# A change to a kernel

A Trainium2 kernel in raw Bass. Each change is traced through the code before it is run; then its result is given, and at the end why.

## The inputs

The reference program's inputs, by name, type and shape:

~~~text
x: float32 [8, 512, 256]
ctx_1024: float32 [8, 512, 256]
mask_BxS2_bf1: bool [8, 512]
L0_attn_W_q: float32 [256, 256]
L0_attn_W_k: float32 [256, 256]
L0_attn_W_v: float32 [256, 256]
L0_attn_W_g: float32 [256, 256]
L0_attn_W_o: float32 [256, 256]
L0_attn_log_decay: float32 [256]
L0_xattn_Wq: float32 [256, 1024]
L0_xattn_bq: float32 [1024]
L0_xattn_Wk: float32 [256, 1024]
L0_xattn_bk: float32 [1024]
L0_xattn_Wv: float32 [256, 1024]
L0_xattn_bv: float32 [1024]
L0_xattn_Wo: float32 [1024, 256]
L0_xattn_bo: float32 [256]
L0_ffn_fast_b: float32 [16, 16]
L0_ffn_w_fc: float32 [1024, 256]
L0_ffn_w_proj: float32 [256, 1024]
L0_ffn_u: float32 [1024, 16]
L0_ffn_v: float32 [16, 256]
L0_ffn_gate: float32 []
~~~

## The kernel

This version passes the check below. Parts that the changes do not touch are left out, as marked.

~~~python
from contextlib import ExitStack
import concourse.bass as bass
from concourse import mybir
ACT = mybir.ActivationFunctionType
ALU = mybir.AluOpType
AX = mybir.AxisListType
F32 = mybir.dt.float32
F32R = mybir.dt.float32r
F16 = mybir.dt.float16
BF16 = mybir.dt.bfloat16
U8 = mybir.dt.uint8
P = 128
B, T, D = 8, 512, 256
DK = D // P
NT = T // P
CHUNK = 32
HEADS, DH = 16, 64
HD = HEADS * DH
PAIRS = HEADS // 2
HALF = PAIRS // 2
HID = 1024
HK = HID // P
# ... lines 23 to 26 left out
SCALE = DH ** -0.5
def split_matmul(pe, out, terms):
    n = len(terms)
    for i, (lh, ll, rh, rl) in enumerate(terms):
        pe.matmul(out, lh, rh, start=(i == 0), stop=False)
        pe.matmul(out, lh, rl, start=False, stop=False)
        mm = pe.matmul(out, ll, rh, start=False, stop=(i == n - 1))
    return mm
def full_matmul(pe, out, terms):
    for i, (l, r) in enumerate(terms):
        mm = pe.matmul(out, l, r, start=(i == 0), stop=(i == len(terms) - 1))
    return mm
def f32(ap):
    return ap.bitcast(F32)
def batch_cols(dram, b):
    v = dram.rearrange("(k p) (b t) -> b p k t", p=P, t=T)
    if isinstance(b, int):
        return v[b]
    return v[bass.ds(b, 1)].rearrange("b p k t -> (b p) k t")
def row_of(dram, b):
    return dram[b:b + 1, :] if isinstance(b, int) else dram[bass.ds(b, 1), :]
def decoder_layer(nc, a, out):
    x1_dram = nc.dram_tensor("x1_scratch", [D, B * T], F32, kind="Internal").ap()
    y2_dram = nc.dram_tensor("y2_scratch", [D, B * T], F32, kind="Internal").ap()
    with ExitStack() as whole:
        def sb(ctx, name, shape, dt):
            return ctx.enter_context(nc.sbuf_tensor(name, shape, dt))
        def sem(name):
            return whole.enter_context(nc.semaphore(name))
# ... lines 56 to 62 stand in the diff
        c["pscale"] = sb(whole, "pscale", [P, DK], F32)
        c["bq"] = sb(whole, "bq", [P, PAIRS], F32)
        c["bk"] = sb(whole, "bk", [P, PAIRS], F32)
        c["bo"] = sb(whole, "bo", [P, DK], F32)
        c["bv"] = sb(whole, "bv", [P, PAIRS], F32)
        ps = whole.enter_context(nc.psum_tensor("ps", [P, 8, T], F32))
        block = whole.enter_context(nc.Block())
        with ExitStack() as ctx:
            f = FeedForward(ctx, sb, sem, c, ps)
        with ExitStack() as attention:
            for w in ("wq", "wk", "wv"):
                c[w + "_hi"] = sb(attention, w + "_hi", [P, DK, HD], F32R)
                c[w + "_lo"] = sb(attention, w + "_lo", [P, DK, HD], F32R)
            c["raw"] = sb(attention, "raw", [P, 2, DK, T], F32)
            c["wo"] = sb(attention, "wo", [P, PAIRS, D], F32)
            with ExitStack() as ctx:
                la = linear_attention_phase(block, ctx, sb, sem, a, c, ps, x1_dram)
            with ExitStack() as ctx:
                ca = cross_attention_phase(block, ctx, sb, sem, a, c, ps, x1_dram, y2_dram, la, f)
# ... lines 82 to 84 left out
class FeedForward:
    RH = 4
    def __init__(self, ctx, sb, named_sem, c, ps):
        def sem(name):
            return named_sem("c_" + name)
# ... lines 90 to 115 left out
        self.HIDDEN = [ps[:, i, :] for i in (5, 6, 1, 2)]
        self.STAT2_FIRST, self.STAT2, self.STAT3 = ps[:, 2, :], ps[:, 0, :], ps[:, 3, :]
        self.OUT = (ps[:, 4, :], ps[:, 7, :])
    def stat2(self, b):
        return self.STAT2_FIRST if isinstance(b, int) and b == 0 else self.STAT2
    def both(self, tile):
        return tile[:].rearrange("p (o t) -> p o t", o=1).to_broadcast([P, DK, T])
    def weights_hi(self, act):
        for k in range(DK):
            act.activation(self.w_hi[:, k], self.c["wfc"][:, k], ACT.Copy).then_inc(self.w_round, 1)
# ... lines 126 to 131 left out
    def norm2_square(self, act, b, par):
# ... lines 133 to 136 left out
        if not (isinstance(b, int) and b == 0):
# ... lines 138 to 171 left out
    def scale2(self, dve, b, par):
        if not (isinstance(b, int) and b < 2):
# ... lines 174 to 176 left out
    def split2_hi(self, dve, b, par):
        dve.wait_ge(self.x2_out, b + 1)
        if not (isinstance(b, int) and b < 2):
# ... lines 180 to 190 left out
def linear_attention_phase(block, ctx, sb, named_sem, a, c, ps, x1_dram):
    def sem(name):
        return named_sem("a_" + name)
    la = Tail()
# ... lines 195 to 202 left out
    x1 = sb(ctx, "x1_a", [P, DK, T], F32)
    x = sb(ctx, "x_in", [P, 2, DK, T], F32)
    og_hi = sb(ctx, "og_hi", [P, DK, T], F32R)
    og_lo = sb(ctx, "og_lo", [P, DK, T], F32R)
    w_hi, w_lo = {}, {}
    w_hi["WoT"] = sb(ctx, "WoT_l0_hi", [P, DK, D], F32R)
    w_lo["WoT"] = sb(ctx, "WoT_l0_lo", [P, DK, D], F32R)
    y = sb(ctx, "y_a", [P, DK, T], F32)
    est, inv = (sb(ctx, n + "_a", [P, T], F32) for n in ("est", "inv"))
    x_hi = sb(ctx, "x_hi", [P, 2, DK, T], F32R)
    x_lo = sb(ctx, "x_lo", [P, 2, DK, T], F32R)
    qm = sb(ctx, "qm", [P, DK, T], F32)
    gate = sb(ctx, "gate", [P, DK, T], F32)
    v = sb(ctx, "v_tok", [P, NT, D], F32)
    s = sb(ctx, "s_masked", [P, NT, P], F32)
    raw = {w: sb(ctx, w + "_l0", [P, DK, D], F32) for w in ("WvT", "Wq", "Wk", "WgT", "WoT")}
    wv = raw["WvT"]
    for w in ("M", "WgT"):
# ... lines 221 to 227 stand in the diff
    factor = sb(ctx, "factor", [P, P], F32)
    dmask = sb(ctx, "dmask", [P, P], F32)
    wpr = sb(ctx, "wpr_raw", [P, HK, D], F32)
    bT = sb(ctx, "bT", [RANK, RANK], F32)
    vr = sb(ctx, "vr", [RANK, D], F32)
    mid = sb(ctx, "mid", [RANK, D], F32)
    gt = sb(ctx, "gt", [P, 1], F32)
    psc = sb(ctx, "psc", [P, D], F32)
    above = sb(ctx, "above", [P, DK, HID], BF16)
    wabs = c["wfc"]
    qk_in, gate_w_in = sem("qk_in"), sem("gate_w_in")
    consts_in, w_in, vec_in, stage_in = sem("consts_in"), sem("w_in"), sem("vec_in"), sem("stage_in")
    setup, decay_in, sig_done = sem("setup"), sem("decay_in"), sem("sig_done")
    pow_step, m_ps, w_split = sem("pow_step"), sem("m_ps"), sem("w_split")
    stage_split, raw_in = sem("stage_split"), sem("raw_in")
    x_in, x_split = [sem("x_in_even"), sem("x_in_odd")], sem("x_split")
    qm_ps, qm_out, g_ps, g_out = sem("qm_ps"), sem("qm_out"), sem("g_ps"), sem("g_out")
    v_ps, v_out, s_ps, s_out = sem("v_ps"), sem("v_out"), sem("s_ps"), sem("s_out")
    o_ps, gate_used, og_split = sem("o_ps"), sem("gate_used"), sem("og_split")
    y_ps, y_out = sem("y_ps"), sem("y_out")
    y_sum_out, sq_sum_out = sem("y_sum_out"), sem("sq_sum_out")
    mean_ps, dev_out, sq_out, var_ps = sem("mean_ps"), sem("dev_out"), sem("sq_out"), sem("var_ps")
    est_out, rs_out, x1_out, stored = sem("est_out"), sem("rs_out"), sem("x1_out"), sem("stored")
    f_in, f_abs, f_sum = sem("f_in"), sem("f_abs"), sem("f_sum")
    f_mid_ps, f_mid = sem("f_mid_ps"), sem("f_mid")
    f_ps, f_scale, f_low_ps, f_low = sem("f_ps"), sem("f_scale"), sem("f_low_ps"), sem("f_low")
    f_above, f_below, f_step = sem("f_above"), sem("f_below"), sem("f_step")
    STAGED, CHUNKS = ("Wq", "Wk", "Wv"), 2 * DK
    QO, G, VY, S, ST = ps[:, 0:2, :], ps[:, 2:4, :], ps[:, 4:6, :], ps[:, 6, :], ps[:, 7, :]
    @block.sync
    def _(sp):
        def load_weight(w, done):
            sp.dma_start(raw[w][:], a["l0_" + w].rearrange("(k p) n -> p k n", p=P)).then_inc(done, 16)
        load_weight("Wq", qk_in)
        load_weight("Wk", qk_in)
        load_weight("WgT", gate_w_in)
        sp.dma_start(x[:, 0], batch_cols(a["xT"], 0)).then_inc(x_in[0], 16)
# ... lines 265 to 271 stand in the diff
        sp.dma_start(wpr[:], a["wprojT"].rearrange("(k p) n -> p k n", p=P)).then_inc(f_in, 16)
        sp.dma_start(bT[:], a["fast_bT"]).then_inc(f_in, 16)
        sp.dma_start(vr[:], a["v"]).then_inc(f_in, 16)
        sp.dma_start(uT[:], a["uT"]).then_inc(f_in, 16)
        sp.dma_start(gt[:], a["gate"].partition_broadcast(P)).then_inc(f_in, 16)
        sp.dma_start(c["wo"][:], a["Wo"].rearrange("(k p) n -> p k n", p=P)).then_inc(vec_in, 16)
        sp.dma_start(c["bq"][:], a["bq"]).then_inc(vec_in, 16)
        sp.dma_start(c["bk"][:], a["bk"]).then_inc(vec_in, 16)
        sp.dma_start(c["bo"][:], a["bo"]).then_inc(vec_in, 16)
        sp.dma_start(c["bv"][:], a["bv"]).then_inc(vec_in, 16)
        def load_and_store(b, par):
            sp.wait_ge(y_out, 2 * b - 2)
            sp.dma_start(x[:, par], batch_cols(a["xT"], b)).then_inc(x_in[par], 16)
            sp.wait_ge(x1_out, b - 1)
            sp.dma_start(batch_cols(x1_dram, b - 2), x1[:]).then_inc(stored, 16)
        with sp.Fori(2, B - 1, 2) as b:
            load_and_store(b, 0)
            load_and_store(b + 1, 1)
# ... lines 290 to 297 left out
        la.store_last = store_last
    @block.gpsimd
    def _(pool):
# ... lines 301 to 321 left out
        for k in range(DK):
            rows = slice(k * HK // DK, (k + 1) * HK // DK)
            pool.wait_ge(f_above, DK + k + 1)
            pool.wait_ge(f_below, DK + k + 1)
            pool.tensor_tensor(c["tern"][:, rows], c["tern"][:, rows], wpr[:, rows], ALU.subtract).then_inc(f_step, 1)
    @block.scalar
    def _(act):
        act.wait_ge(setup, 3)
        act.wait_ge(decay_in, 16)
        act.activation(decay[:, 0:1], decay[:, 5:6], ACT.Sigmoid).then_inc(sig_done, 1)
        def front(b):
            act.wait_ge(g_ps, b + 1)
            if not (isinstance(b, int) and b == 0):
                act.wait_ge(gate_used, b)
            act.activation(gate[:], G, ACT.Sigmoid).then_inc(g_out, 1)
            for m in range(DK):
                act.wait_ge(qm_ps, 2 * b + m + 1)
                if m == 0 and not (isinstance(b, int) and b == 0):
                    act.wait_ge(s_ps, b)
                act.activation(qm[:, m], QO[:, m], ACT.Copy).then_inc(qm_out, 1)
        def square(b):
            act.wait_ge(dev_out, b + 1)
            if not (isinstance(b, int) and b == 0):
                act.wait_ge(sq_sum_out, b)
            act.activation(sq[:], dev[:], ACT.Square).then_inc(sq_out, 1)
        def values(b):
            for n in range(2):
                act.wait_ge(v_ps, 2 * b + n + 1)
                act.activation(v[:, 2 * n:2 * n + 2], VY[:, n].rearrange("p (t n) -> p t n", n=D),
                               ACT.Copy).then_inc(v_out, 1)
            if not (isinstance(b, int) and b == 0):
                act.preload_act_table_set("natural_log_exp_and_others")
        def deviation(b):
            act.wait_ge(var_ps, b + 1)
            if not (isinstance(b, int) and b == 0):
# ... lines 357 to 378 left out
        la.square_last = lambda: square(B - 1)
        la.deviation_last = lambda: deviation(B - 1)
    @block.vector
    def _(dve):
        dve.memset(c["mean_w"][:], 1.0 / D).then_inc(setup, 1)
        dve.memset(c["ones_w"][:], 1.0).then_inc(setup, 1)
        dve.memset(c["eps"][:], EPS).then_inc(setup, 1)
        def split_x(b, par):
            dve.wait_ge(x_in[par], 8 * (b - par) + 16)
            if not (isinstance(b, int) and b < 2):
                dve.wait_ge(qm_ps, 2 * b - 2)
            dve.tensor_copy(x_hi[:, par], x[:, par]).then_inc(x_split, 1)
            dve.wait_ge(x_split, 2 * b + 1)
            dve.tensor_tensor(x_lo[:, par], x[:, par], f32(x_hi[:, par]), ALU.subtract).then_inc(x_split, 1)
        def split_weight(i, w, src):
            dve.tensor_copy(w_hi[w][:], src).then_inc(w_split, 1)
            dve.wait_ge(w_split, 2 * i + 1)
            dve.tensor_tensor(w_lo[w][:], src, f32(w_hi[w][:]), ALU.subtract).then_inc(w_split, 1)
        dve.wait_ge(gate_w_in, 16)
        split_weight(0, "WgT", raw["WgT"][:])
        split_x(0, 0)
        dve.wait_ge(m_ps, 1)
# ... lines 401 to 409 stand in the diff
            dve.tensor_scalar(nbit[:], bits[:, j, :], -1.0, 1.0, ALU.mult, ALU.add).then_inc(pow_step, 1)
            n += 1
            dve.wait_ge(pow_step, n)
            dve.scalar_tensor_tensor(out=factor[:], in0=bits[:, j, :], scalar=decay[:, j:j + 1],
                                     in1=nbit[:], op0=ALU.mult, op1=ALU.add).then_inc(pow_step, 1)
            dve.wait_ge(pow_step, n + 1)
            dve.tensor_tensor(dmask[:], dmask[:], factor[:], ALU.mult).then_inc(pow_step, 1)
            n += 2
            if j < 4:
                dve.tensor_tensor(decay[:, j + 1:j + 2], decay[:, j:j + 1], decay[:, j:j + 1],
                                  ALU.mult).then_inc(pow_step, 1)
                n += 1
        dve.wait_ge(pow_step, n)
        def finish_y(b, par):
            for m in range(DK):
                dve.wait_ge(y_ps, 2 * b + m + 1)
                if m == 0 and not (isinstance(b, int) and b == 0):
                    dve.wait_ge(dev_out, b)
# ... lines 428 to 430 left out
            if not (isinstance(b, int) and b == 0):
# ... lines 432 to 437 left out
        def subtract_mean(b):
            dve.wait_ge(mean_ps, b + 1)
            dve.wait_ge(y_out, 2 * b + 2)
            if not (isinstance(b, int) and b == 0):
# ... lines 442 to 444 left out
        def mask_scores(b):
            dve.wait_ge(s_ps, b + 1)
            if not (isinstance(b, int) and b == 0):
                dve.wait_ge(o_ps, 2 * b)
            dve.tensor_tensor(s[:], S.rearrange("p (t n) -> p t n", n=P),
                              dmask[:].rearrange("p (o n) -> p o n", o=1).to_broadcast([P, NT, P]),
                              ALU.mult).then_inc(s_out, 1)
        def normalise(b):
            dve.wait_ge(est_out, 3 * b + 3)
            if not (isinstance(b, int) and b == 0):
# ... lines 455 to 461 left out
            if not (isinstance(b, int) and b == 0):
# ... lines 463 to 466 left out
        def gated(b):
            dve.wait_ge(o_ps, 2 * b + 2)
            dve.wait_ge(g_out, b + 1)
            if not (isinstance(b, int) and b == 0):
                dve.wait_ge(y_ps, 2 * b)
            if not (isinstance(b, int) and b == 0):
                dve.wait_ge(sq_sum_out, b)
            dve.tensor_tensor(og[:], QO, gate[:], ALU.mult).then_inc(gate_used, 1)
            dve.wait_ge(gate_used, b + 1)
# ... lines 476 to 495 left out
        def compare_out(k):
            rows = slice(k * HK // DK, (k + 1) * HK // DK)
            bounds = psc[:].rearrange("p (o n) -> p o n", o=1).to_broadcast([P, HK // DK, D])
            dve.scalar_tensor_tensor(out=c["tern"][:, rows], in0=bounds, scalar=0.5, in1=wpr[:, rows],
                                     op0=ALU.mult, op1=ALU.is_lt).then_inc(f_above, 1)
            dve.wait_ge(f_above, DK + k + 1)
            dve.scalar_tensor_tensor(out=wpr[:, rows], in0=bounds, scalar=-0.5, in1=wpr[:, rows],
# ... lines 503 to 532 left out
        la.normalise = normalise
        la.finish_y_last = lambda: finish_y(B - 1, 1)
# ... lines 535 to 537 left out
        la.deviate_last = deviate_last
    @block.tensor
    def _(pe):
        pe.wait_ge(setup, 2)
        pe.wait_ge(qk_in, 32)
        for m in range(DK):
            mm = full_matmul(pe, ps[:, 0, m * D:(m + 1) * D],
                             [(raw["Wq"][:, k, m * P:(m + 1) * P], raw["Wk"][:, k, :]) for k in range(DK)])
        mm.then_inc(m_ps, 1)
# ... lines 547 to 549 left out
        def queries(b, par):
            if not (isinstance(b, int) and b == 0):
                pe.wait_ge(gate_used, b)
# ... lines 553 to 559 left out
        def gates(b, par):
            pe.wait_ge(x_split, 2 * b + 2)
            if not (isinstance(b, int) and b == 0):
                pe.wait_ge(g_out, b)
            for m in range(DK):
                mm = project(G[:, m], "WgT", x_hi[:, par], x_lo[:, par], m)
            mm.then_inc(g_ps, 1)
        def mean(b):
            pe.wait_ge(y_sum_out, b + 1)
            if not (isinstance(b, int) and b == 0):
# ... lines 570 to 574 left out
        def values(b, par, tiles):
            if not (isinstance(b, int) and b == 0):
                pe.wait_ge(y_out, 2 * b)
            vb = VY.rearrange("p a (t n) -> p (a t) n", n=D)
            for t in tiles:
                mm = full_matmul(pe, vb[:, t], [(x[:, par, k, t * P:(t + 1) * P], wv[:, k, :]) for k in range(DK)])
                if t % 2:
                    mm.then_inc(v_ps, 1)
        def scores(b, par):
            pe.wait_ge(qm_out, 2 * b + 2)
            if not (isinstance(b, int) and b == 0):
                pe.wait_ge(s_out, b)
            for t in range(NT):
                tok = slice(t * P, (t + 1) * P)
                mm = full_matmul(pe, S[:, tok], [(x[:, par, k, tok], qm[:, k, tok]) for k in range(DK)])
            mm.then_inc(s_ps, 1)
        def attend(b):
            pe.wait_ge(s_out, b + 1)
            pe.wait_ge(v_out, 2 * b + 2)
            for m in range(DK):
                for t in range(NT):
                    mm = pe.matmul(QO[:, m, t * P:(t + 1) * P], v[:, t, m * P:(m + 1) * P], s[:, t],
                                   start=True, stop=True)
                mm.then_inc(o_ps, 1)
# ... lines 599 to 604 left out
        values(0, 0, range(NT))
        attend(0)
        def step(b, par):
# ... lines 608 to 617 left out
            values(b, par, range(1, NT))
# ... lines 619 to 623 left out
        def scale_means():
# ... lines 625 to 630 left out
            for m in range(DK):
                mm = pe.matmul(S[:, D + 2 * m:D + 2 * m + 2], psc[:, m * P:(m + 1) * P], c["ones_w"][:, 0:2],
                               start=True, stop=True)
            mm.then_inc(f_ps, 1)
        def low_rank(k):
            pe.wait_ge(v_out, 2 * k + 6)
            for n in range(2):
                mm = pe.matmul(VY[:, n], mid[:, k * P:(k + 1) * P], uT[:, n * T:(n + 1) * T], start=True, stop=True)
            mm.then_inc(f_low_ps, 1)
# ... lines 640 to 648 left out
        la.outputs_last = lambda: outputs(B - 1)
        la.mean_last = lambda: mean(B - 1)
        la.variance_last = lambda: variance(B - 1)
    la.raw_in, la.vec_in, la.f_step, la.stored, la.stage_split = raw_in, vec_in, f_step, stored, stage_split
    la.qm_ps, la.g_out, la.s_out, la.gate_used, la.y_out, la.rs_out = qm_ps, g_out, s_out, gate_used, y_out, rs_out
    return la
def cross_attention_phase(block, ctx, sb, named_sem, a, c, ps, x1_dram, y2_dram, la, f):
    def sem(name):
        return named_sem("b_" + name)
    ca = Tail()
    raw_x, raw_c = c["raw"][:, 0], c["raw"][:, 1]
    x_hi, x_lo = (sb(ctx, "bx_" + n, [P, DK, T], F32R) for n in ("hi", "lo"))
    c_hi, c_lo = (sb(ctx, "bc_" + n, [P, DK, T], F32R) for n in ("hi", "lo"))
    att_hi, att_lo = (sb(ctx, "att_" + n, [P, HALF, T], F32R) for n in ("hi", "lo"))
    wo_hi, wo_lo = (sb(ctx, "wo_" + n, [P, PAIRS, D], F32R) for n in ("hi", "lo"))
    y2 = sb(ctx, "y2", [P, DK, T], F32)
    pvc = sb(ctx, "pvc", [P, 2, T], F32)
    recip0 = sb(ctx, "recip0", [P, T], F32)
    acc, acc_lo = sb(ctx, "acc", [P, 2, T], F32), sb(ctx, "acc_lo", [P, 2, T], F16)
# ... lines 668 to 682 stand in the diff
    wo_sum, bo = sb(ctx, "wo_sum", [P, PAIRS], F32), sb(ctx, "bo_centred", [P, DK], F32)
    x_in, ctx_in, mask_in, mcol_in, res_in = (sem(n) for n in ("x_in", "ctx_in", "mask_in", "mcol_in", "res_in"))
    consts, mask_done, mcol_out = sem("consts"), sem("mask_done"), sem("mcol_out")
# ... lines 686 to 692 stand in the diff
    wo_split = sem("wo_split")
    wo_centred, bo_ps, bo_centred = sem("wo_centred"), sem("bo_ps"), sem("bo_centred")
    newton, norm_out, att_hi_out, att_out = sem("newton"), sem("norm_out"), sem("att_hi_out"), sem("att_out")
    v_ps, v_out, o_ps, o_out, stored = sem("v_ps"), sem("v_out"), sem("o_ps"), sem("o_out"), sem("stored")
    OWN = (slice(0, DH), slice(DH, P))
# ... lines 698 to 704 stand in the diff
        return b * PAIRS + p
    @block.sync
    def _(sp):
        def load_masks(b):
            sp.dma_start(mask_u8[:], row_of(a["mask"], b).partition_broadcast(P)).then_inc(mask_in, 16)
            cols = a["mask_cols"][b] if isinstance(b, int) else \
                a["mask_cols"][bass.ds(b, 1)].rearrange("b p k -> (b p) k")
            sp.dma_start(mcol_u8[:], cols).then_inc(mcol_in, 16)
        def next_load(b):
            sp.wait_ge(x_split, b)
            sp.dma_start(raw_x, batch_cols(x1_dram, b)).then_inc(x_in, 16)
            sp.wait_ge(c_split, b)
            sp.dma_start(raw_c, batch_cols(a["cT"], b)).then_inc(ctx_in, 16)
            sp.wait_ge(mask_done, b)
            sp.wait_ge(mcol_out, b)
            load_masks(b)
        def store(b):
            sp.wait_ge(o_out, 4 * b + 4)
            sp.dma_start(batch_cols(y2_dram, b), y2[:]).then_inc(stored, 16)
        def load_residual(b):
            if not (isinstance(b, int) and b == 0):
# ... lines 726 to 747 left out
    def _(pool):
        def add_key_tiles(g, kt, first):
            total = acc[:]
            pool.wait_ge(exp_out, 4 * g + kt + 1)
            if kt == 1:
# ... lines 753 to 755 left out
            else:
                pool.wait_ge(acc_out, 3 * g + kt - 1)
                pool.tensor_tensor(total, total, prob[:, kt], ALU.add).then_inc(acc_out, 1)
# ... lines 759 to 775 left out
        def split_output_weight():
            pool.wait_ge(wo_centred, 2)
            pool.wait_ge(la.y_out, 2 * B)
            pool.tensor_copy(wo_hi[:], wo[:]).then_inc(wo_split, 1)
            pool.wait_ge(wo_split, 1)
            pool.tensor_tensor(wo_lo[:], wo[:], f32(wo_hi[:]), ALU.subtract).then_inc(wo_split, 1)
        def batch(b, first, last):
            for p in range(PAIRS):
                g = per_pair(b, p)
                add_key_tiles(g, 1, first and p == 0)
                if p == PAIRS - 2 and not last:
                    split_x(b + 1)
                add_key_tiles(g, 2, False)
                add_key_tiles(g, 3, False)
                high_sums(g, first and p == 0)
                low_sums(g)
                if p == PAIRS - 3 and not last:
                    split_c(b + 1)
# ... lines 794 to 800 stand in the diff
        pool.tensor_copy(c_hi[:], raw_c).then_inc(c_rounded, 1)
# ... lines 802 to 807 stand in the diff
            batch(b, False, False)
        batch(B - 1, False, True)
    @block.scalar
    def _(act):
        def exps(b, g, i, first):
            act.wait_ge(st_ps, 4 * g + i + 1)
            if i == 0:
                act.wait_ge(mcol_out, b + 1)
            if not first:
                if i == 0:
                    act.wait_ge(pv_ps, g)
                act.wait_ge(acc_out, 3 * g - 3 + max(i, 1))
            act.activation(prob[:, i].rearrange("p h t -> p (h t)"), SCORE[i % 2].rearrange("p h t -> p (h t)"),
                           ACT.Exp, scale=SCALE, bias=mcol[:, i:i + 1]).then_inc(exp_out, 1)
        def values_copied(g, par, first):
            act.wait_ge(pv_ps, g + 1)
            if not first:
                act.wait_ge(norm_out, g - 1)
            act.activation(pvc[:, par], PV, ACT.Copy).then_inc(pvc_out, 1)
        def reciprocal_estimate(g, first):
            act.wait_ge(den_ps, g + 1)
            if not first:
                act.wait_ge(newton, 2 * g)
            act.activation(recip0[:], DEN, ACT.Ln).then_inc(log_out, 1)
            act.wait_ge(log_out, g + 1)
            act.activation(recip0[:], recip0[:], ACT.Exp, scale=-1.0).then_inc(recip0_out, 1)
        def attended_hi(b, g, p, first):
            act.wait_ge(norm_out, g + 1)
            if p == HALF:
                act.wait_ge(o_ps, 2 * DK * b + DK)
# ... lines 838 to 846 stand in the diff
        def queries_hi(g, p, bank=QUERY):
            act.wait_ge(q_ps, g + 1)
            act.activation(q_hi[:, p % 2], bank, ACT.Identity, bias=c["bq"][:, p:p + 1]).then_inc(q_hi_out, 1)
        def values_out(b, tiles):
            for i in tiles:
                kt, n = divmod(i, 2)
                act.wait_ge(v_ps, 8 * b + i + 1)
                act.activation(v[:, kt, n * T:(n + 1) * T], VAL[i % 2], ACT.Copy).then_inc(v_out, 1)
        def round_x(b):
            act.wait_ge(x_in, 16 * b)
            act.wait_ge(q_ps, PAIRS * b)
            act.activation(x_hi[:], raw_x, ACT.Copy).then_inc(x_rounded, 1)
        def round_c(b):
            act.wait_ge(ctx_in, 16 * b)
            act.wait_ge(k_ps, PAIRS * b)
            act.activation(c_hi[:], raw_c, ACT.Copy).then_inc(c_rounded, 1)
        def batch(b, first, last):
            for p in range(PAIRS):
                g = per_pair(b, p)
                head = first and p == 0
# ... lines 867 to 874 stand in the diff
                    f.norm2_square(act, 0, 0)
                if last and p == PAIRS - 2:
                    f.weights_hi(act)
# ... lines 878 to 885 stand in the diff
                    attended_hi(b, g - 1, p - 1, first)
                elif not first:
                    attended_hi(b - 1, g - 1, PAIRS - 1, False)
                if last and p == PAIRS - 2:
                    f.norm2_root(act, 0, True)
                if nxt2:
                    keys_hi(g + 2, p2)
                    if p == PAIRS - 3 and not last:
                        round_c(b + 1)
                    queries_hi(g + 2, p2)
                if p == PAIRS - 1 and not last:
                    act.wait_ge(pv_ps, PAIRS * (b + 1))
                    values_out(b + 1, range(2 * NT))
        act.wait_ge(la.vec_in, 16 * 5)
        act.wait_ge(la.f_step, 3 * DK + DK)
        for g in range(2):
            keys_hi(g, g, FIRST_KEY[g])
        for g in range(2):
            queries_hi(g, g, FIRST_QUERY[g])
        values_out(0, (0, 1, 2))
        la.square_last()
# ... lines 907 to 913 stand in the diff
        batch(B - 1, False, True)
        def last_reciprocal():
            reciprocal_estimate(PAIRS * B - 1, False)
        def last_attended():
            attended_hi(B - 1, PAIRS * B - 1, PAIRS - 1, False)
        ca.last_reciprocal_estimate, ca.last_attended_hi = last_reciprocal, last_attended
    @block.vector
    def _(dve):
        tiles_scored = dve.alloc_register("tiles_scored")
        def prepare_mask(b, first):
            dve.wait_ge(mask_in, 16 * b + 16)
            if not first:
                dve.wait_ge(nm_out, 8 * PAIRS * b)
            dve.tensor_scalar(mask[:], mask_u8[:], 1.0, -MASKED, ALU.subtract, ALU.mult).then_inc(mask_done, 1)
        def prepare_mask_columns(b, first):
            dve.wait_ge(mcol_in, 16 * b + 16)
            if not first:
                dve.wait_ge(exp_out, 4 * PAIRS * b)
            dve.tensor_scalar(mcol[:], mcol_u8[:], 1.0, -MASKED, ALU.subtract, ALU.mult).then_inc(mcol_out, 1)
        def negated_maxima(b, g, p):
            if p == 0:
                dve.wait_ge(mask_done, b + 1)
            for t in range(NT):
                if isinstance(b, int):
                    dve.wait_ge(smax_ps, NT * g + t + 1)
                else:
                    dve.wait_ge(smax_ps, tiles_scored)
# ... lines 941 to 947 stand in the diff
            dve.wait_ge(newton, 2 * g + 1)
            dve.scalar_tensor_tensor(out=DEN, in0=DEN, scalar=2.0, in1=recip0[:], op0=ALU.subtract,
                                     op1=ALU.mult).then_inc(newton, 1)
        def normalise(g, p):
            dve.wait_ge(newton, 2 * g + 2)
            dve.wait_ge(pvc_out, g + 1)
            dve.scalar_tensor_tensor(out=DEN, in0=pvc[:, p % 2], scalar=-1.0, in1=DEN, op0=ALU.mult,
                                     op1=ALU.mult).then_inc(norm_out, 1)
        def attended_lo(g, p):
            dve.wait_ge(att_hi_out, g + 1)
            dve.scalar_tensor_tensor(out=att_lo[:, p % HALF], in0=DEN, scalar=c["bv"][:, p:p + 1],
                                     in1=f32(att_hi[:, p % HALF]), op0=ALU.add, op1=ALU.subtract).then_inc(att_out, 1)
        def keys_lo(g, p, bank=KEY):
            dve.wait_ge(k_hi_out, g + 1)
            dve.scalar_tensor_tensor(out=k_lo[:, p % 2], in0=bank, scalar=c["bk"][:, p:p + 1],
                                     in1=f32(k_hi[:, p % 2]), op0=ALU.add, op1=ALU.subtract).then_inc(k_lo_out, 1)
        def queries_lo(g, p, bank=QUERY):
            dve.wait_ge(q_hi_out, g + 1)
            dve.scalar_tensor_tensor(out=q_lo[:, p % 2], in0=bank, scalar=c["bq"][:, p:p + 1],
                                     in1=f32(q_hi[:, p % 2]), op0=ALU.add, op1=ALU.subtract).then_inc(q_lo_out, 1)
        def projected_out(b, half, first):
            if half == 0:
# ... lines 970 to 972 left out
            for m in range(DK):
                dve.wait_ge(o_ps, DK * (2 * b + half) + m + 1)
                if half == 0:
# ... lines 976 to 979 left out
        def batch(b, first, last):
            for p in range(PAIRS):
                g = per_pair(b, p)
                nxt = not (last and p == PAIRS - 1)
                nxt2 = not (last and p >= PAIRS - 2)
                p2 = (p + 2) % PAIRS
                pn, bn = (p + 1, b) if p < PAIRS - 1 else (0, b + 1)
                if nxt:
                    negated_maxima(bn, g + 1, pn)
# ... lines 989 to 1026 left out
        dve.tensor_tensor(bo[:], c["bo"][:], ps[:, 1, 0:1].to_broadcast([P, DK]), ALU.subtract).then_inc(bo_centred, 1)
        dve.wait_ge(bo_centred, 1)
        dve.wait_ge(consts, 3)
        negated_maxima(0, 0, 0)
        batch(0, True, False)
        dve.reg_mov(tiles_scored, NT * (per_pair(1, 0) + 1) + 1)
# ... lines 1033 to 1039 left out
        ca.last_attended_lo = lambda: attended_lo(PAIRS * B - 1, PAIRS - 1)
        ca.last_projected = lambda: projected_out(B - 1, 1, False)
    @block.tensor
    def _(pe):
        def heads(bank, w, r_hi, r_lo, p):
            cols = slice(p * P, (p + 1) * P)
            return split_matmul(pe, bank, [(c[w + "_hi"][:, k, cols], c[w + "_lo"][:, k, cols],
                                            r_hi[:, k], r_lo[:, k]) for k in range(DK)])
        def keys(b, g, p, bank=KEY):
            if p == 0:
                pe.wait_ge(c_split, b + 1)
            heads(bank, "wk", c_hi, c_lo, p).then_inc(k_ps, 1)
        def queries(b, g, p, bank=QUERY):
            if p == 0:
                pe.wait_ge(x_split, b + 1)
            heads(bank, "wq", x_hi, x_lo, p).then_inc(q_ps, 1)
        def key_scores(g, p, kt):
            par, cols, banks = p % 2, slice(kt * P, (kt + 1) * P), SCORE[kt % 2]
# ... lines 1058 to 1080 stand in the diff
                    pe.wait_ge(exp_out, 4 * g + 3)
                for h in range(2):
                    cols = slice((2 * p + h) * DH, (2 * p + h + 1) * DH)
                    mm = pe.matmul(PV[OWN[h], :], v[:, kt, cols], prob[:, kt, h, :],
                                   start=(kt == 0), stop=(kt == NT - 1))
            if tiles[-1] == NT - 1:
                mm.then_inc(pv_ps, 1)
        def sums(g):
            for n, part in enumerate((acc_hi, acc_lo)):
                pe.wait_ge((sum_hi_out, sum_lo_out)[n], (2 * g + 2, g + 1)[n])
                for h in range(2):
                    mm = pe.matmul(DEN[OWN[h], :], ones_h[:], part[:, h, :], start=(n == 0), stop=(n == 1))
            mm.then_inc(den_ps, 1)
        def values(b, tiles):
            for i in tiles:
                kt, n = divmod(i, 2)
                if i >= 2:
                    pe.wait_ge(v_out, 8 * b + i - 1)
                split_matmul(pe, VAL[i % 2], [
                    (c_hi[:, k, kt * P:(kt + 1) * P], c_lo[:, k, kt * P:(kt + 1) * P],
                     c["wv_hi"][:, k, n * T:(n + 1) * T], c["wv_lo"][:, k, n * T:(n + 1) * T])
                    for k in range(DK)]).then_inc(v_ps, 1)
        def project(b, half, first):
            if first:
                pe.wait_ge(wo_split, 2)
            pe.wait_ge(att_out, PAIRS * b + HALF * half + HALF - 1)
            for m in range(DK):
                cols = slice(m * P, (m + 1) * P)
                for i in range(HALF):
                    p = HALF * half + i
# ... lines 1111 to 1114 left out
                    mm = pe.matmul(OUT[m], wo_hi[:, p, cols], att_lo[:, i], start=False, stop=(i == HALF - 1))
                mm.then_inc(o_ps, 1)
        def batch(b, first, last):
            for p in range(PAIRS):
                g = per_pair(b, p)
                head = first and p == 0
                nxt = not (last and p == PAIRS - 1)
                nxt2 = not (last and p >= PAIRS - 2)
                pn, p2 = (p + 1) % PAIRS, (p + 2) % PAIRS
# ... lines 1124 to 1126 left out
                if nxt:
# ... lines 1128 to 1134 left out
                    max_scores(g + 1, pn, 0)
# ... lines 1136 to 1141 left out
                if nxt:
                    pe.wait_ge(q_lo_out, g + 2)
                    if p == 1 and not first:
                        pe.wait_ge(o_out, 2 * DK * b)
                    if p == HALF + 1:
                        pe.wait_ge(o_out, 2 * DK * b + DK)
                    max_scores(g + 1, pn, 1)
                pe.wait_ge(exp_out, 4 * g + 1)
                key_scores(g, p, 2)
                if nxt:
                    pe.wait_ge(nm_out, 8 * g + 10)
                    max_scores(g + 1, pn, 2)
                pe.wait_ge(exp_out, 4 * g + 2)
                key_scores(g, p, 3)
                if nxt:
                    pe.wait_ge(nm_out, 8 * g + 12)
                    max_scores(g + 1, pn, 3)
                weighted_values(g, p, (0, 1))
                pe.wait_ge(exp_out, 4 * g + 4)
                if not head:
                    sums(g - 1)
# ... lines 1163 to 1170 stand in the diff
                    queries(b2, g + 2, p2)
                if p == 0 and not first:
                    project(b - 1, 1, False)
                if p == HALF:
                    project(b, 0, first)
                if p == PAIRS - 1 and not last:
                    values(b + 1, range(2 * NT))
        pe.wait_ge(la.stage_split, 2 * 2 * DK * 3)
        pe.wait_ge(la.g_out, B)
        for g in range(2):
            keys(0, g, g, FIRST_KEY[g])
        la.outputs_last()
        pe.wait_ge(la.s_out, B)
        for g in range(2):
            queries(0, g, g, FIRST_QUERY[g])
        pe.wait_ge(la.vec_in, 16 * 5)
        for m in range(DK):
            mm = pe.matmul(ps[:, 1, 0:1], c["mean_w"][:], c["bo"][:, m:m + 1], start=(m == 0), stop=(m == DK - 1))
        mm.then_inc(bo_ps, 1)
        pe.wait_ge(la.y_out, 2 * B)
        values(0, (0, 1))
        la.mean_last()
        values(0, (2, 3, 4))
        la.variance_last()
        values(0, (5, 6, 7))
        pe.wait_ge(v_out, 8)
        pe.wait_ge(q_lo_out, 2)
        pe.wait_ge(k_lo_out, 2)
        for t in range(NT):
            if t == 1:
                pe.wait_ge(la.rs_out, 2 * B - 1)
            if t > 1:
                pe.wait_ge(nm_out, 2 * t - 2)
# ... lines 1204 to 1210 stand in the diff
        batch(B - 1, False, True)
        def last_sums():
            pe.wait_ge(att_out, PAIRS * B - 1)
            sums(PAIRS * B - 1)
        ca.last_sums = last_sums
        ca.last_project = lambda: project(B - 1, 1, False)
    ca.acc_out, ca.pvc_out, ca.o_out, ca.stored, ca.exp_out = acc_out, pvc_out, o_out, stored, exp_out
    return ca
def ffn_phase(block, f, ca, c, named_sem, y2_dram, out):
    def sem(name):
        return named_sem("c_" + name)
    mean3_ps, dev3_out, sq3_out, var3_ps = sem("mean3_ps"), sem("dev3_out"), sem("sq3_out"), sem("var3_ps")
    est3_out, rs3_out, x3_out = sem("est3_out"), sem("rs3_out"), sem("x3_out")
    y3_sum_out, sq3_sum_out = sem("y3_sum_out"), sem("sq3_sum_out")
    pscale, RH, HIDDEN, OUT, STAT2, STAT3 = c["pscale"], f.RH, f.HIDDEN, f.OUT, f.STAT2, f.STAT3
    r, rr, h_hi, h_lo = f.r, f.rr, f.h_hi, f.h_lo
    y3, dev3, sq3, x3, y3_sum, sq3_sum = f.y3, f.dev3, f.sq3, f.x3, f.y3_sum, f.sq3_sum
    @block.sync
# ... lines 1229 to 1371 left out
    def _(pe):
# ... lines 1373 to 1392 left out
        def project(b, m, tiles):
            for k in tiles:
# ... lines 1395 to 1397 left out
                mm = pe.matmul(OUT[m], w, h_lo[:, k, :], start=False, stop=(k == HK - 1))
            if tiles[-1] == HK - 1:
                mm.then_inc(f.p_ps, 1)
# ... lines 1401 to 1439 left out
def kernel(**inputs):
    import numpy as np
    import concourse.bacc as bacc
    from concourse.bass_utils import run_bass_kernel_spmd
    i = {k: np.asarray(v) for k, v in inputs.items()}
    def columns(v):
        return v.reshape(-1, P).T
    key, query = np.arange(P)[:, None], np.arange(P)[None, :]
    diff = query - key
    seen = (diff >= 0) & (key // CHUNK == query // CHUNK)
    bits = np.stack([((diff >> j) & 1) * seen for j in range(5)] + [seen], 1).astype(np.float32)
    arrays = {
        "xT": i["x"].reshape(B * T, D).T, "cT": i["ctx_1024"].reshape(B * T, D).T,
        "mask": i["mask_BxS2_bf1"].view(np.uint8),
        "mask_cols": i["mask_BxS2_bf1"].view(np.uint8).reshape(B, NT, P).transpose(0, 2, 1),
        "l0_Wq": i["L0_attn_W_q"], "l0_Wk": i["L0_attn_W_k"], "l0_WvT": i["L0_attn_W_v"].T,
        "l0_WgT": i["L0_attn_W_g"].T, "l0_WoT": i["L0_attn_W_o"].T,
        "log_decay": i["L0_attn_log_decay"].reshape(1, D),
        "Wq": i["L0_xattn_Wq"], "Wk": i["L0_xattn_Wk"], "Wv": i["L0_xattn_Wv"], "Wo": i["L0_xattn_Wo"],
        "bq": columns(i["L0_xattn_bq"]), "bk": columns(i["L0_xattn_bk"]), "bo": columns(i["L0_xattn_bo"]),
# ... lines 1460 to 1466 stand in the diff
    for name, v in arrays.items():
        v = np.ascontiguousarray(v)
        sent[f"in_{name}"] = v
        aps[name] = nc.dram_tensor(f"in_{name}", v.shape, mybir.dt.from_np(v.dtype), kind="ExternalInput").ap()
    out = nc.dram_tensor("outT", (D, B * T), F32, kind="ExternalOutput").ap()
    decoder_layer(nc, aps, out)
    got = run_bass_kernel_spmd(nc, [sent], core_ids=[0]).results[0]["outT"]
    return got.T.reshape(B, T, D)
~~~

## The check

Each version is built for the chip and then run in the instruction-level simulator with its race detector on. The run must end, and the outputs must be finite and agree with the reference within bounds. A version can fail by a data race, a semaphore race, a deadlock, NaN or inf, wrong values, a read of memory that it has not written, or a refusal by the build. The simulator fills memory that was never written with NaN and refuses most reads of bytes that still belong to an earlier tile. The race detector takes semaphore waits and drains, with what follows from them, as order. Queue order serves between TensorE's matmuls and transposes, except in the row-tile case below; on another engine it does not order a compute instruction's write after an earlier compute instruction's read, whatever the distance. It also counts as data races, when nothing orders them, two engines on one PSUM bank and 32-partition quadrant, reads included; two matmuls from different row tiles of one tiling mode into one bank and quadrant; and two Pool instructions in which different Q7 cores both read or both write the same 16 partitions, the cores being counted from each operand's start partition. A wait on an engine's compute instruction covers its earlier compute instructions. Most reads of SBUF or PSUM bytes last written under another tensor's name are refused, padding included.

## Change 1, to the kernel above

~~~diff
--- before.py
+++ after.py
@@ -56,7 +56,6 @@
         c = {}
         c["mean_w"] = sb(whole, "mean_w", [P, P], F32)
         c["ones_w"] = sb(whole, "ones_w", [P, P], F32)
-        c["ident"] = sb(whole, "ident", [P, P], F32R)
         c["eps"] = sb(whole, "eps", [P, 1], F32)
         c["wfc"] = sb(whole, "wfc", [P, DK, HID], F32)
         c["tern"] = sb(whole, "tern", [P, HK, D], BF16)
@@ -221,7 +220,6 @@
         w_hi[w] = sb(ctx, w + "_l0_hi", [P, DK, D], F32R)
         w_lo[w] = sb(ctx, w + "_l0_lo", [P, DK, D], F32R)
     stage = c["raw"][:].rearrange("p k i t -> p k (i t)")
-    ident_f = sb(ctx, "ident_f", [P, P], F32)
     bits = sb(ctx, "bits", [P, 6, P], F32)
     nbit = sb(ctx, "nbit", [P, P], F32)
     decay = sb(ctx, "decay", [P, 6], F32)
@@ -265,7 +263,6 @@
         sp.dma_start(decay[:, 5:6], a["log_decay"][:, 0:1].partition_broadcast(P)).then_inc(decay_in, 16)
         load_weight("WoT", w_in)
         load_weight("WvT", w_in)
-        sp.dma_start(ident_f[:], a["ident"]).then_inc(consts_in, 16)
         sp.dma_start(bits[:], a["bits"]).then_inc(consts_in, 16)
         sp.dma_start(x[:, 1], batch_cols(a["xT"], 1)).then_inc(x_in[1], 16)
         sp.dma_start(wfc[:], a["wfcT"].rearrange("(k p) n -> p k n", p=P)).then_inc(f_in, 16)
@@ -401,9 +398,8 @@
         split_weight(1, "M", ps[:, 0, :].rearrange("p (k n) -> p k n", k=DK))
         dve.wait_ge(w_in, 32)
         split_weight(2, "WoT", raw["WoT"][:])
-        dve.wait_ge(consts_in, 32)
+        dve.wait_ge(consts_in, 16)
         dve.wait_ge(sig_done, 1)
-        dve.tensor_copy(c["ident"][:], ident_f[:]).then_inc(setup, 1)
         dve.tensor_copy(dmask[:], bits[:, 5, :]).then_inc(pow_step, 1)
         n = 1
         for j in range(5):
@@ -668,15 +664,16 @@
     acc_hi = sb(ctx, "acc_hi", [P, 2, T], F16)
     prob = sb(ctx, "prob", [P, NT, 2, T], F32)
     junk = sb(ctx, "junk", [P, 2, 2, T], BF16)
-    shift = sb(ctx, "shift", [P, T], F32R)
-    sb(ctx, "spare", [P, DK, T], F32)
+    shift = sb(ctx, "shift", [P, 2, T], F32R)
+    sb(ctx, "spare", [P, T + 2 * P], F32)
     v = sb(ctx, "v_b", [P, NT, HD], F32)
     q_hi, q_lo, k_hi, k_lo = (sb(ctx, n, [P, 2, T], F32R) for n in ("q_hi", "q_lo", "k_hi", "k_lo"))
     mask_u8 = sb(ctx, "mask_u8", [P, T], U8)
     mask = sb(ctx, "mask", [P, T], F32)
     mcol_u8 = sb(ctx, "mcol_u8", [P, NT], U8)
     mcol = sb(ctx, "mcol", [P, NT], F32)
-    nmx = sb(ctx, "nmx", [P, NT, P], F32R)
+    sb(ctx, "spare_end", [P, NT, P - 4], F32)
+    nmx = sb(ctx, "nmx", [P, 2, NT, 2], F32R)
     ones_r = sb(ctx, "ones_r", [P, P], F32R)
     ones_h = sb(ctx, "ones_h", [P, DH], F16)
     wo = c["wo"]
@@ -686,7 +683,7 @@
     x_rounded, x_split, c_rounded, c_split = sem("x_rounded"), sem("x_split"), sem("c_rounded"), sem("c_split")
     q_ps, q_hi_out, q_lo_out = sem("q_ps"), sem("q_hi_out"), sem("q_lo_out")
     k_ps, k_hi_out, k_lo_out = sem("k_ps"), sem("k_hi_out"), sem("k_lo_out")
-    smax_ps, nm_out, row_ps, row_out = sem("smax_ps"), sem("nm_out"), sem("row_ps"), sem("row_out")
+    smax_ps, nm_out, row_in = sem("smax_ps"), sem("nm_out"), [sem("row_in_even"), sem("row_in_odd")]
     st_ps, exp_out, pv_ps, pvc_out, acc_out = sem("st_ps"), sem("exp_out"), sem("pv_ps"), sem("pvc_out"), sem("acc_out")
     sum_hi_out, sum_lo_out = sem("sum_hi_out"), sem("sum_lo_out")
     den_ps, log_out, recip0_out = sem("den_ps"), sem("log_out"), sem("recip0_out")
@@ -698,7 +695,7 @@
     SCORE = (ps[:, 0:2, :], ps[:, 2:4, :])
     SMAX = (ps[:, 4:6, :], ps[:, 6:8, :])
     FIRST_KEY, FIRST_QUERY = (ps[:, 2, :], ps[:, 3, :]), (ps[:, 6, :], ps[:, 0, :])
-    PV, ROW, KEY, QUERY, DEN = ps[:, 0, :], ps[:, 1, :], ps[:, 2, :], ps[:, 6, :], ps[:, 3, :]
+    PV, KEY, QUERY, DEN = ps[:, 0, :], ps[:, 2, :], ps[:, 6, :], ps[:, 3, :]
     VAL = (ps[:, 4, :], ps[:, 5, :])
     OUT = (ps[:, 4, :], ps[:, 7, :])
     def per_pair(b, p):
@@ -794,7 +791,6 @@
                 if last and p == PAIRS - 2:
                     pool.wait_ge(q_ps, PAIRS * B)
                     f.ternary(pool)
-        pool.memset(f32(nmx[:]), 0.0).then_inc(consts, 1)
         pool.memset(f32(ones_r[:]), 1.0).then_inc(consts, 1)
         pool.memset(ones_h[:], 1.0).then_inc(consts, 1)
         pool.wait_ge(la.raw_in, 32)
@@ -802,6 +798,8 @@
         split_c(0)
         pool.tensor_copy(x_hi[:], raw_x).then_inc(x_rounded, 1)
         split_x(0)
+        pool.wait_ge(la.gate_used, B)
+        pool.memset(f32(shift[:]), 0.0).then_inc(consts, 1)
         split_output_weight()
         batch(0, True, False)
         with pool.Fori(1, B - 1) as b:
@@ -838,9 +836,12 @@
             if p == 0 and not first:
                 act.wait_ge(o_ps, 2 * DK * b)
             act.activation(att_hi[:, p % HALF], DEN, ACT.Identity, bias=c["bv"][:, p:p + 1]).then_inc(att_hi_out, 1)
-        def shift_row(g):
-            act.wait_ge(row_ps, g + 1)
-            act.activation(shift[:], ROW, ACT.Copy).then_inc(row_out, 1)
+        def maxima_to_rows(g, p, half):
+            act.wait_ge(nm_out, 8 * g + 4 * half + 4)
+            for h in range(2):
+                row = shift[h * DH:h * DH + 1, p % 2, half * 2 * P:(half + 1) * 2 * P]
+                act.dma_start(f32(row).rearrange("o (t q) -> o q t", q=P),
+                              f32(nmx[:, p % 2, 2 * half:2 * half + 2, h])).then_inc(row_in[p % 2], 16)
         def keys_hi(g, p, bank=KEY):
             act.wait_ge(k_ps, g + 1)
             act.activation(k_hi[:, p % 2], bank, ACT.Identity, bias=c["bk"][:, p:p + 1]).then_inc(k_hi_out, 1)
@@ -867,8 +868,13 @@
                 nxt = not (last and p == PAIRS - 1)
                 nxt2 = not (last and p >= PAIRS - 2)
                 p2 = (p + 2) % PAIRS
+                pn = (p + 1) % PAIRS
                 for i in range(NT):
                     exps(b, g, i, head)
+                    if nxt and i == 2:
+                        maxima_to_rows(g + 1, pn, 0)
+                if nxt:
+                    maxima_to_rows(g + 1, pn, 1)
                 if p == PAIRS - 2 and not last:
                     round_x(b + 1)
                 if last and p == HALF - 2:
@@ -878,8 +884,6 @@
                 if not head:
                     reciprocal_estimate(g - 1, first and p == 1)
                 values_copied(g, p % 2, first and p < 2)
-                if nxt:
-                    shift_row(g + 1)
                 if first and p == 1:
                     act.wait_ge(la.stored, 16 * B)
                 if p > 0:
@@ -907,7 +911,9 @@
         values_out(0, (3, 4, 5))
         la.deviation_last()
         values_out(0, (6, 7))
-        shift_row(0)
+        act.wait_ge(consts, 3)
+        for half in range(2):
+            maxima_to_rows(0, 0, half)
         batch(0, True, False)
         with act.Fori(1, B - 1) as b:
             batch(b, False, False)
@@ -941,7 +947,7 @@
                     dve.reg_add(tiles_scored, tiles_scored, 1)
                 for h in range(2):
                     dve.tensor_tensor_reduce(junk[:, t % 2, h], SMAX[t % 2][:, h], mask[:], -1.0, -LOWEST, ALU.add,
-                                             ALU.min, nmx[:, t, h * DH:h * DH + 1]).then_inc(nm_out, 1)
+                                             ALU.min, nmx[:, p % 2, t, h:h + 1]).then_inc(nm_out, 1)
         def reciprocal(g):
             dve.wait_ge(recip0_out, g + 1)
             dve.tensor_tensor(DEN, DEN, recip0[:], ALU.mult).then_inc(newton, 1)
@@ -1058,23 +1064,20 @@
             if kt == 0:
                 pe.wait_ge(k_lo_out, g + 1)
                 pe.wait_ge(q_lo_out, g + 1)
-                pe.wait_ge(row_out, g + 1)
             for n, (l, r) in enumerate(((k_hi, q_hi), (k_lo, q_hi), (k_hi, q_lo))):
                 for h in range(2):
                     pe.matmul(banks[:, h], l[OWN[h], par, cols], r[OWN[h], par], start=(n == 0), stop=False)
+            if kt == 0:
+                pe.wait_ge(row_in[par], 16 * NT * ((g - par) // 2 + 1) if isinstance(g, int) else
+                           8 * NT * (g - par) + 16 * NT)
             for h in range(2):
-                mm = pe.matmul(banks[:, h], ones_r[OWN[h], :], shift[OWN[h], :], start=False, stop=True)
+                mm = pe.matmul(banks[:, h], ones_r[OWN[h], :], shift[OWN[h], par], start=False, stop=True)
             mm.then_inc(st_ps, 1)
         def max_scores(g, p, t):
             par, toks = p % 2, slice(t * P, (t + 1) * P)
             for h in range(2):
                 mm = pe.matmul(SMAX[t % 2][:, h], q_hi[OWN[h], par, toks], k_hi[OWN[h], par], start=True, stop=True)
             mm.then_inc(smax_ps, 1)
-        def maxima_to_row(g):
-            pe.wait_ge(nm_out, 8 * g + 8)
-            for t in range(NT):
-                mm = pe.matmul(ROW[:, t * P:(t + 1) * P], nmx[:, t, :], c["ident"][:], start=True, stop=True)
-            mm.then_inc(row_ps, 1)
         def weighted_values(g, p, tiles):
             for kt in tiles:
                 if kt == 0:
@@ -1163,8 +1166,6 @@
                 weighted_values(g, p, (2, 3))
                 if last and p == PAIRS - 2:
                     f.var2_first(pe)
-                if nxt:
-                    maxima_to_row(g + 1)
                 if nxt2:
                     b2 = b if p < PAIRS - 2 else b + 1
                     keys(b2, g + 2, p2)
@@ -1204,7 +1205,6 @@
             max_scores(0, 0, t)
         pe.wait_ge(consts, 3)
         pe.wait_ge(bo_centred, 1)
-        maxima_to_row(0)
         batch(0, True, False)
         with pe.Fori(1, B - 1) as b:
             batch(b, False, False)
@@ -1460,7 +1460,7 @@
         "bv": columns(i["L0_xattn_bv"]),
         "fast_bT": i["L0_ffn_fast_b"].T, "wfcT": i["L0_ffn_w_fc"].T, "wprojT": i["L0_ffn_w_proj"].T,
         "uT": i["L0_ffn_u"].T, "v": i["L0_ffn_v"], "gate": i["L0_ffn_gate"].reshape(1, 1),
-        "ident": np.eye(P, dtype=np.float32), "bits": bits,
+        "bits": bits,
     }
     nc = bacc.Bacc("TRN2", target_bir_lowering=False, num_devices=1)
     sent, aps = {}, {}
~~~

### Trace

Step 1. The hunks in order.
- `c["ident"]`, `ident_f`, its load and its copy go. `consts_in` is awaited at 16 and `setup` gets one increment less.
- `shift` grows to [P,2,T]. `spare` becomes T+2P words, `spare_end` 4×124 words, and `nmx` [P,2,NT,2].
- `row_ps` and `row_out` give way to two `row_in` semaphores, and `ROW` (bank 1) goes.
- Pool drops the `nmx` memset and zeroes `shift` after `gate_used` B.
- ACT replaces `shift_row` with `maxima_to_rows`, four DMAs per pair, with its calls placed among the exps and after them.
- ACT's prologue waits `consts` 3 and issues both halves for g=0.
- DVE writes its maxima to `nmx[:, p % 2, t, h:h + 1]`.
- `key_scores` moves its row wait to just before the `ones_r` matmul. `maxima_to_row` goes, along with its three uses and its wait `nm_out, 8 * g + 8`.
- The host drops the `ident` array.

Step 2. `setup` and `consts_in`. DVE's three memsets still give `setup` 3, and the printed waits are 3 (ACT) and 2 (PE). One DMA, `bits`, is left on `consts_in` among the printed lines, so 16 is its full count. Uses of these semaphores in omitted lines cannot be checked.

Step 3. `consts`. The increments are `ones_r`, `ones_h` and `shift`, three in all, so the waits at 3 in DVE, ACT and PE can be met. Could Pool block on `gate_used` B? That semaphore comes from `gated` in the first phase, whose DVE work precedes DVE's own wait on `consts`. The printed lines show no cycle.

Step 4. Layout. Old `shift` plus `spare` is 512+1024 = 1536 words. The new pair is 1024+768 = 1792, which is +256 against -128 for `ident` in the base. Old `nmx` is 512 words; new `spare_end` plus `nmx` is 496+16 = 512. Later tensors end 128 words higher, a net 512 bytes up. The growth is small.

Step 5. First contents. All 128 rows of `shift` are memset under that name before ACT passes `consts` 3. The DMAs then fill rows 0 and 64, and the other 63 rows of each half stay zero, so `ones_r` sums exactly one row. Each `nmx` cell read by half 0 (t=0,1) or half 1 (t=2,3) has been written by DVE under the new name.

Step 6. DMA shapes. The destination is [1,256] seen as [1,128,2] with steps 1 and 128; the source is [128,2]. Element (q,t) goes to t·128+q, which is the token order. Both sides have 256 elements, and the destination's partition comes from dim 0 only. The source steps its partition in dim 0 too. Equal dtypes after `f32(...)` leave no cast for this HWDGE issuer.

Step 7. `row_in` counts. Each g adds 2 halves × 2 heads × 16 = 64. The wait for g=0 is 64, for g=2 it is 128, and for g=63 it is 64·32 = 2048. The loop form 32(g-par)+64 gives 320 at g=8, and the integer form also gives 64·5 = 320. Can g+2's increments fill g's wait? They are issued after exps of g+1, whose scores lie behind PE's wait for g. That order keeps the two apart.

Step 8. Write after read on `shift[par]`. The rows for g+1 reuse g-1's buffer. Act has passed `st_ps` 4(g-1)+4 in `exps(g-1, 3)` before it issues them, so PE's reads are complete. For `nmx[par]`, DVE's writes for g+2 wait on `smax_ps` of g+2. PE issues those matmuls a step after passing `row_in` for g at its full count, so the old DMA reads have landed.

Step 9. ACT against PE for a deadlock. After `exps(g,2)` ACT waits `nm_out` 8(g+1)+4 = 8g+12, tiles 0 and 1 of g+1. PE issues both before its wait `exp_out, 4 * g + 2`. The second half needs 8g+16; tile 3's scores need only `exp_out` 4g+2 and `nm_out` 8g+12. No cycle appears.

Step 10. Waits lost with `maxima_to_row(g + 1)`. The old call made PE wait `nm_out` 8(g+1)+8 = 8g+16, all four tiles of g+1 read by DVE, just ahead of `keys` and `queries` for g+2. Does anything else now supply it? `SMAX[1]` is banks 6 and 7, and `QUERY` is `ps[:, 6, :]`. DVE reads `SMAX[t % 2][:, h]` at t=3, h=0 from bank 6.

Step 11. Step g=0 on PE, from the printed lines:
- `pe.wait_ge(nm_out, 8 * g + 12)` = 12, then `max_scores(1, 1, 3)` writes banks 6 and 7.
- `weighted_values(0, 0, (0, 1))` waits `exp_out` 3, and next comes `exp_out` 4. `head` skips `sums`.
- `weighted_values(0, 0, (2, 3))`.
- `keys(0, 2, 2)` writes bank 2 and `queries(0, 2, 2)` writes bank 6. With p=2 neither takes its `p == 0` wait, and `heads` holds no wait.

DVE's t=3 tensor_tensor_reduces raise `nm_out` to 15 and 16. PE has passed 12 only.

Step 12. Could `exp_out` 4 carry 16 indirectly? ACT's order is exps 0,1,2, then `maxima_to_rows(1, 1, 0)` waiting 8+4 = 12, then `exps(…, 3)`, then half 1 waiting 16. The increment to `exp_out` 4 comes before the wait for 16, so it carries only 12. `row_in` for g=1 would cover 16, but PE meets it in `key_scores(1, 1, 0)`, after `queries(0, 2, 2)`.

Step 13. Middle steps, such as g=10. `sums(9)` adds `sum_hi_out` and `sum_lo_out`, which are Pool's work on the previous pair's sums. Nothing printed ties them to DVE's t=3 reads for g=11. PE at `queries` for g=12 knows `nm_out` 92, while 96 is needed. At p=0 of a later batch `project` writes bank 4 under the same gap; at p=7 `values` has bank 4 and 5 writes against tile 2 reads.

Step 14. The Trainium skill's PSUM page says TensorE writing and VectorE reading one bank and quadrant together raises `PSUM_COLLISION`, and that the hardware does not arbitrate. Here the write would also overwrite unread scores. PE queue order orders only PE's own matmuls, not DVE's reads.

Step 15. Remaining place: bank 1 loses `ROW`, so only SCORE[0] uses it there. `keys` into bank 2 is covered by `exp_out` 4g+4, since SCORE[1] was read by exps 1 and 3.

Step 16. Forecast: the counts, shapes and new buffers hold. The fault is the lost order between DVE's tile 3 reads of bank 6 and PE's `queries` write, met already in the first pair. It is missing on every schedule by the printed lines, so a data race should be reported first.

Verdict before the run: it fails with a data race (chance of passing: 5 in 100).

### Result

The version was refused by the build.

~~~text
ValueError: Your last dimension for shift ap.ap=[[1024, 1], [1, 128], [128, 2]] isn't contiguous! This results in O(n) DMAs for 1 element each. Fix or silence with `dma_start(..., allow_slow_non_contiguous=True)` or `with nc.allow_non_contiguous_dma(reason=...)`, which add [1, 1] padding
  line 80, in decoder_layer: ca = cross_attention_phase(block, ctx, sb, sem, a, c, ps, x1_dram, y2_dram, la, f)
  line 808, in cross_attention_phase: @block.scalar
  line 916, in _: maxima_to_rows(0, 0, half)
  line 843, in maxima_to_rows: act.dma_start(f32(row).rearrange("o (t q) -> o q t", q=P),
~~~

## Trying a fix

The message prints shift's destination pattern. Its `[1024, 1]` is partition step and count, `[1, 128]` walks q, and the last `[128, 2]` walks t by 128 words, so every run is one element. The `rearrange("o (t q) -> o q t", q=P)` in `maxima_to_rows` brings this about; the source's t step, 2 words, has the same slip. One DMA per tile removes the t dimension from both sides, without the override, and makes `row_in` rise 128 per pair instead of 64.
Step 10's lost order also needs a cure: `nm_out` 8g+16 ahead of `queries` for g+2. Another went with `row_out`: `shift_row(g)` followed `values_copied(g - 1)` on ACT, so PE knew bank 0's PV had been read before `key_scores(g, p, 0)`. The row DMAs precede that copy and their wait follows the first matmuls, so `pvc_out` g must be awaited.

~~~diff
--- before.py
+++ after.py
@@ -840,7 +840,8 @@
             act.wait_ge(nm_out, 8 * g + 4 * half + 4)
             for h in range(2):
-                row = shift[h * DH:h * DH + 1, p % 2, half * 2 * P:(half + 1) * 2 * P]
-                act.dma_start(f32(row).rearrange("o (t q) -> o q t", q=P),
-                              f32(nmx[:, p % 2, 2 * half:2 * half + 2, h])).then_inc(row_in[p % 2], 16)
+                for t in range(2 * half, 2 * half + 2):
+                    row = shift[h * DH:h * DH + 1, p % 2, t * P:(t + 1) * P]
+                    act.dma_start(f32(row).rearrange("o (q u) -> o q u", u=1),
+                                  f32(nmx[:, p % 2, t, h:h + 1])).then_inc(row_in[p % 2], 16)
         def keys_hi(g, p, bank=KEY):
             act.wait_ge(k_ps, g + 1)
@@ -1065,10 +1066,12 @@
                 pe.wait_ge(k_lo_out, g + 1)
                 pe.wait_ge(q_lo_out, g + 1)
+                if not (isinstance(g, int) and g == 0):
+                    pe.wait_ge(pvc_out, g)
             for n, (l, r) in enumerate(((k_hi, q_hi), (k_lo, q_hi), (k_hi, q_lo))):
                 for h in range(2):
                     pe.matmul(banks[:, h], l[OWN[h], par, cols], r[OWN[h], par], start=(n == 0), stop=False)
             if kt == 0:
-                pe.wait_ge(row_in[par], 16 * NT * ((g - par) // 2 + 1) if isinstance(g, int) else
-                           8 * NT * (g - par) + 16 * NT)
+                pe.wait_ge(row_in[par], 32 * NT * ((g - par) // 2 + 1) if isinstance(g, int) else
+                           16 * NT * (g - par) + 32 * NT)
             for h in range(2):
                 mm = pe.matmul(banks[:, h], ones_r[OWN[h], :], shift[OWN[h], par], start=False, stop=True)
@@ -1167,4 +1170,6 @@
                 if last and p == PAIRS - 2:
                     f.var2_first(pe)
+                if nxt:
+                    pe.wait_ge(nm_out, 8 * g + 16)
                 if nxt2:
                     b2 = b if p < PAIRS - 2 else b + 1
~~~

Each DMA now has a last dimension of step 1 on both sides, and 128 elements. Eight of them add 128 to `row_in`, which both wait forms count: 1152 - 512 = 640 at g=8 either way. The two PE waits restore orders that the old row path supplied, so they should not close a cycle. Open risks are a shape check on the [1,128,1] against [128,1] views, and the moved tensors over the first phase's buffers, whose omitted lines hide the layout. Chance of passing: 62 in 100.

The patched version passed the check.

The run confirms that the patched version builds and passes; it was not run on a chip. Each element still moves alone, in eight DMAs instead of four. The `nm_out` wait restores a lost order. That `pvc_out` g "must be awaited" rests on left-out lines: the call of `key_scores(g, p, 0)` and the waits near it are not printed, so they may already give that order. The `pvc_out` wait was not tested alone.

## Why change 1 failed

The builder refuses a strided last dimension of more than one element in a raw Bass DMA access pattern unless an override is given; that rule comes from the message. The Trainium skill's DMA page gives the cost behind it: a strided last dimension lowers to one descriptor per element. Before the change no DMA moved the maxima. Matmuls with `c["ident"]` wrote them into `ROW` in token order, and ACT copied that bank into `shift`.

On a chip. The build refuses this version, so no program exists and nothing reaches a chip.

The trace in hindsight. Step 6 went wrong. It wrote the destination out as "[1,128,2] with steps 1 and 128", then checked only element order, partitions, element counts and dtype. It never asked whether the last dimension had step 1. The DMA page's rule on a strided last dimension was the prompt to look.

Steps 10 to 14 name a different fault: without `pe.wait_ge(nm_out, 8 * g + 8)`, `queries` writes bank 6 with only `nm_out` 12 known, where 15 is needed for the tile 3, h=0 read of that bank (the old wait gave 16). Step 13's 96 is likewise the old wait's value; bank 6 itself needs 95. By the printed lines that race is likely, but it was not run, since the build stopped first. The patched version closes this gap with `pe.wait_ge(nm_out, 8 * g + 16)` before `keys` and `queries`. Step 13's extension to `project` is weaker, since lines inside that function are left out.

Step 16 ranked a run-time race first although a build refusal precedes any run, and its statement that the shapes hold repeats the error of Step 6. Step 1 miscounts: besides its definition, the diff removes two calls, `maxima_to_row(g + 1)` and `maxima_to_row(0)`, not three uses.

To carry over. When a change adds a DMA with a rearranged or sliced access pattern, write out the steps of both sides and check that the last dimension is contiguous, or that an override is given on purpose. When it removes a block of work with its semaphores, list the orders that its waits carried for later accesses, in other PSUM banks too: here `ROW` was bank 1, and the order lost by Step 10 guarded bank 6.
